# Sort phase of the GNN edge kernel: the place reduction moved to ScalarE, the low record product moved to VectorE, and the record and scratch buffers rearranged

A Trainium2 kernel in raw Bass, reviewed for correctness before it was run.

## The reference

~~~python
import numpy as np
import jax
import jax.numpy as jnp
def _softmax(x, axis=-1):
    return jax.nn.softmax(x, axis=axis)
def _gelu(x):
    return jax.nn.gelu(x, approximate=True)
def _silu(x):
    return jax.nn.silu(x)
def _sigmoid(x):
    return jax.nn.sigmoid(x)
def _layernorm(x, axis=-1, eps=1e-05):
    m = jnp.mean(x, axis=axis, keepdims=True)
    v = jnp.var(x, axis=axis, keepdims=True)
    return (x - m) / jnp.sqrt(v + eps)
def _scatter_add(tgt, idx, src, axis=0):
    return tgt.at[idx].add(src)
def _segment_sum(src, seg, n):
    return jax.ops.segment_sum(src, seg, n)
kernel_name = 'mk_gnn_resnorm_d1_gnn_r8_3e2c7a'
def setup_inputs(seed: int=0):
    np.random.seed(seed)
    _w = jnp.asarray
    def _rec_inputs():
        import jax
        import jax.numpy as jnp
        _gk = jax.random.key(seed)
        x = -0.000202 + 1 * jax.random.normal(jax.random.fold_in(_gk, 1), (12500, 128), jnp.float32)
        _s = jax.random.randint(jax.random.fold_in(_gk, 2), (200000,), 0, 12500, jnp.int32)
        _d = jax.random.randint(jax.random.fold_in(_gk, 3), (200000,), 0, 12500, jnp.int32)
        _loop = jnp.arange(12500, dtype=jnp.int32)
        src = jnp.concatenate([_s, _d, _loop])
        dst = jnp.concatenate([_d, _s, _loop])
        _o = jnp.argsort(dst, stable=True)
        src = src[_o]
        dst = dst[_o]
        return (x, src, dst)
    x, src, dst = _rec_inputs()
    def _L0_gnn_setup():
        import jax, jax.numpy as jnp
        import numpy as np
        N_NODES = 6250
        N_EDGES = 100000
        DIM = 128
        ATTN_DIM = 64
        key = jax.random.key(seed)
        ks = jax.random.split(key, 8)
        X = jax.random.normal(ks[0], (N_NODES, DIM), dtype=jnp.float32)
        edge_index = jax.random.randint(ks[1], (2, N_EDGES), 0, N_NODES, dtype=jnp.int64)
        s = 1.0 / np.sqrt(DIM)
        sa = 1.0 / np.sqrt(ATTN_DIM)
        Wq = jax.random.uniform(ks[2], (DIM, ATTN_DIM), jnp.float32, -s, s)
        Wk = jax.random.uniform(ks[3], (DIM, ATTN_DIM), jnp.float32, -s, s)
        Wphi = jax.random.uniform(ks[4], (ATTN_DIM,), jnp.float32, -sa, sa)
        Wy_w = jax.random.uniform(ks[5], (DIM, DIM), jnp.float32, -s, s)
        Wy_b = jax.random.uniform(ks[6], (DIM,), jnp.float32, -s, s)
        We = jax.random.uniform(ks[7], (ATTN_DIM, DIM), jnp.float32, -sa, sa)
        return {'X': X, 'edge_index': edge_index, 'Wq': Wq, 'Wk': Wk, 'Wphi': Wphi, 'Wy_w': Wy_w, 'Wy_b': Wy_b, 'We': We}
    _L0_gnn_all = _L0_gnn_setup()
    _L0_gnn_in = {k: v for k, v in _L0_gnn_all.items() if k in ('Wq', 'Wk', 'Wphi', 'Wy_w', 'Wy_b', 'We')}
    del _L0_gnn_all
    return {'x': x, 'src': src, 'dst': dst, 'L0_gnn_Wq': _L0_gnn_in['Wq'], 'L0_gnn_Wk': _L0_gnn_in['Wk'], 'L0_gnn_Wphi': _L0_gnn_in['Wphi'], 'L0_gnn_Wy_w': _L0_gnn_in['Wy_w'], 'L0_gnn_Wy_b': _L0_gnn_in['Wy_b'], 'L0_gnn_We': _L0_gnn_in['We']}
def reference(x, src, dst, L0_gnn_Wq, L0_gnn_Wk, L0_gnn_Wphi, L0_gnn_Wy_w, L0_gnn_Wy_b, L0_gnn_We):
    import jax
    import jax.numpy as jnp
    def _L0_gnn_ref(X, edge_index, Wq, Wk, Wphi, Wy_w, Wy_b, We):
        import jax, jax.numpy as jnp
        import numpy as np
        N_NODES = 6250
        N_EDGES = 100000
        DIM = 128
        ATTN_DIM = 64
        N = X.shape[0]
        src, dst = (edge_index[0], edge_index[1])
        q = (X @ Wq)[src]
        k = (X @ Wk)[dst]
        e = jnp.tanh(q + k)
        scores = e @ Wphi
        scores = scores - jnp.max(scores)
        exp_scores = jnp.exp(scores)
        denom = jax.ops.segment_sum(exp_scores, src, num_segments=N)
        alpha = exp_scores / (denom[src] + 1e-09)
        vy = (X @ Wy_w + Wy_b)[dst]
        ve = e @ We
        msg = alpha[:, None] * (vy + ve)
        out = jax.ops.segment_sum(msg, src, num_segments=N)
        return out
    edge_index = jnp.stack([src, dst])
    x = _layernorm(x + _L0_gnn_ref(x, edge_index, L0_gnn_Wq, L0_gnn_Wk, L0_gnn_Wphi, L0_gnn_Wy_w, L0_gnn_Wy_b, L0_gnn_We), axis=-1)
    return x
_drawn_inputs = setup_inputs
def setup_inputs(seed=0):
    import zlib
    import numpy as np
    out = dict(_drawn_inputs(seed))
    spreads = {}
    factors = {}
    for name, (base, spread) in spreads.items():
        noise = np.random.default_rng([zlib.crc32(name.encode()), seed]).standard_normal(out[name].shape)
        drawn = base * np.exp(spread * noise) if base else spread * noise
        out[name] = jnp.asarray(drawn.astype(out[name].dtype))
    for name, factor in factors.items():
        out[name] = (out[name] * factor).astype(out[name].dtype)
    return out
~~~

## The kernel before

This version passed the check below.

Parts that the change does not touch are left out, as marked.

~~~python
import concourse.bass as bass
from concourse import mybir
from contextlib import ExitStack
PARTS = 128
COLS = 64
UNIT = 16
QUAD = 4
UNITS_PER_ROW = COLS // UNIT
CHUNK = 16
SORT_CHUNK = 28
QUADS_PER_CHUNK = CHUNK // QUAD
LOOSE_BOUND = 30.0
FAR = 65536.0
ENGINES = ("sync", "gpsimd", "vector", "scalar", "tensor")
class Line:
    def __init__(self, engine, sem):
        self.engine, self.sem, self.n = engine, sem, 0
    def after(self):
        if self.n:
            self.engine.wait_ge(self.sem, self.n)
    def did(self, made):
        made.then_inc(self.sem, 1)
        self.n += 1
def gnn_program(nc, x, src, dst, Wq, Wk, Wphi, Wy_w, Wy_b, We, out):
    f32, i32, u32 = mybir.dt.float32, mybir.dt.int32, mybir.dt.uint32
    bf16, f16 = mybir.dt.bfloat16, mybir.dt.float16
    ALU, ACT, AX = mybir.AluOpType, mybir.ActivationFunctionType, mybir.AxisListType
    N, D = x.shape
    E = src.shape[0]
    A = Wq.shape[1]
    NB = -(-N // PARTS)
    LAST = N - (NB - 1) * PARTS
    NT = -(-E // PARTS)
    EW = E // PARTS
    EREST = E - EW * PARTS
    ROW = A + D
    SUMS = D + A + 1
    SLOT = ROW + A + 1
    PB = 4
    assert PB * NB <= 512
    TPG = min(NT, (PARTS * COLS - NB * (UNIT - 1)) // PARTS // PB * PB)
    NG = -(-NT // TPG)
    g_tiles = [min(TPG, NT - g * TPG) for g in range(NG)]
    GAP = UNIT - 1 + PARTS - 1
    max_tiles = (E + NB * GAP) // PARTS
    NTS = -(-max_tiles // CHUNK) * CHUNK
    NQD = NTS // QUAD
    LIST = NTS * PARTS
    MAPC = 32
    assert NTS <= PARTS * MAPC and N + 1 < 1 << 14 and NB * (UNIT - 1) < PARTS * COLS // 2
    NBL = 8
    NBH = -(-NB // NBL)
    assert TPG * NBL <= 512
    GB = 4
    NE = NB + 1
    UPG = PARTS * UNITS_PER_ROW
    NQ = -(-NB // GB)
    XR = 4
    TX = 4
    MANY = 1 << 20
    NHC = -(-TPG // SORT_CHUNK)
    assert SORT_CHUNK % PB == 0
    QUADS = SORT_CHUNK // PB
    UNIT_BITS, TILE_BITS = UNIT.bit_length() - 1, PARTS.bit_length() - 1
    assert UNIT == 1 << UNIT_BITS and PARTS == 1 << TILE_BITS
    table = nc.dram_tensor("table", (N + 1, ROW), f32).ap()
    slist = nc.dram_tensor("sorted_list", (LIST + PARTS * COLS, 1), i32).ap()
    lolist = nc.dram_tensor("src_in_block_list", (NTS, PARTS), bf16).ap()
    ctx = ExitStack()
    def sb(where, name, shape, dt):
        return where.enter_context(nc.sbuf_tensor(name, shape, dt))
    def sem(name):
        return ctx.enter_context(nc.semaphore(name))
    with ctx:
        bank = [ctx.enter_context(nc.psum_tensor(f"bank{i}", [PARTS, 512], f32)) for i in range(8)]
        row1 = sb(ctx, "row_1_to_128", [PARTS, PARTS], f32)
        part = sb(ctx, "partition_number", [PARTS, 1], f32)
        identf = sb(ctx, "identity_f32", [PARTS, PARTS], f32)
        identb = sb(ctx, "identity_bf16", [PARTS, PARTS], bf16)
        before = sb(ctx, "before", [PARTS, PARTS], bf16)
        before_far = sb(ctx, "before_far", [PARTS, PARTS], bf16)
        ones = sb(ctx, "ones", [PARTS, PARTS], bf16)
        wkq = sb(ctx, "wk_wq", [D, 2 * A], f32)
        wy = sb(ctx, "wy", [D, D], f32)
        web = sb(ctx, "we_bias", [A + 1, D], f32)
        phi = sb(ctx, "phi", [PARTS, A], f32)
        row0 = sb(ctx, "table_row_0", [1, ROW], f32)
        stat = sb(ctx, "stat", [PARTS, 8], f32)
        BOUND, NSHIFT, RMAX, GMAX, EPS9, TMP = (stat[:, i:i + 1] for i in range(6))
        passes = sb(ctx, "passes", [1, 1], i32)
        used = sb(ctx, "tiles_used", [1, 1], i32)
        q3 = sb(ctx, "q_parts", [PARTS, NB * 3 * A], bf16)
        bmap = sb(ctx, "tile_blocks", [PARTS, 2, MAPC], i32)
        q3v = q3[:, :].rearrange("p (b s f) -> p b s f", s=3, f=A)
        fences = {k: sem(f"fence_{k}") for k in ENGINES}
        def fence(e, name, n):
            e.drain().then_inc(fences[name], 1)
            for other in ENGINES:
                if other != name:
                    e.wait_ge(fences[other], n)
        def spread(col, n, m):
            return col.rearrange("p (a m) -> p a m", a=1).to_broadcast([PARTS, n, m])
        sort, early = ExitStack(), ExitStack()
        blk = sb(sort, "edge_block", [PARTS, NT], bf16)
        rec_hi = sb(sort, "record_high", [PARTS, NT], f16)
        rec_lo = sb(sort, "record_low", [PARTS, NT], f32)
        rowbc = sb(sort, "row_0_to_nb_chunk", [PARTS, QUADS, NB, PB], bf16)
        row1s = sb(sort, "row_1_to_128_sort_chunk", [PARTS, QUADS, PARTS, PB], bf16)
        row1t = sb(sort, "row_1_to_cols_sort_chunk", [PARTS, QUADS, COLS, PB], bf16)
        sortd = sb(sort, "sorted_groups", [PARTS, NG, COLS], i32)
        dest = sb(sort, "unit_destinations", [PARTS, NG * UNITS_PER_ROW], i32)
        base = sb(sort, "base_parts", [PARTS, 2, NG, NB], bf16)
        counted = ExitStack()
        counts = sb(counted, "tile_block_counts", [PARTS, NG, NBH * NBL], bf16)
        srcs = sb(early, "src_edges", [PARTS, NT], i32)
        dsts = sb(early, "dst_edges", [PARTS, NT], i32)
        blk_hi = sb(early, "edge_block_high", [PARTS, NT], bf16)
        blk_lo = sb(early, "edge_block_low", [PARTS, NT], bf16)
        hoth = sb(early, "block_high_onehots", [PARTS, 3, NBH, TPG], bf16)
        hotl = sb(early, "block_low_onehots", [PARTS, 3, NBL, TPG], bf16)
        rowt = sb(early, "row_0_to_nbh_tiles", [PARTS, max(NBH, NBL), TPG], bf16)
        tiles_of = sb(early, "tile_counts", [NBH, 2, TPG * NBL], bf16)
        xin = sb(early, "x_in", [PARTS, XR, GB, D], f32)
        xT = sb(early, "xT", [PARTS, 2, GB * PARTS], f32)
        kst = sb(early, "k_and_q", [PARTS, XR, GB, 2 * A], f32)
        rest = sb(early, "q_rest", [PARTS, 2, GB, A], f32)
        ZU = max(z for z in range(1, 129) if LIST // PARTS % z == 0)
        zeros = sb(early, "zero_records", [PARTS, ZU], i32)
        tmp = sortd[:, :, :].rearrange("p g e -> p (g e)")[:, 0:NT]
        high = rec_lo[:, :].bitcast(i32)
        edges_loaded, pads_set, weights_loaded = sem("edges_loaded"), sem("pads_set"), sem("weights_loaded")
        iotas_made, consts_made, row0_made, row0_stored = sem("iotas_made"), sem("consts_made"), sem("row0_made"), sem("row0_stored")
        zeros_made, list_zeroed, table_x_stored = sem("zeros_made"), sem("list_zeroed"), sem("table_x_stored")
        rows_made, vector_line = sem("rows_made"), sem("vector_line")
        block_int, block_made, high_int, high_made = sem("block_int"), sem("block_made"), sem("high_int"), sem("high_made")
        dst_scaled, rec_hi_int, rec_lo_int = sem("dst_scaled"), sem("rec_hi_int"), sem("rec_lo_int")
        x_loaded = [sem(f"x_loaded_{i}") for i in range(XR)]
        k_stored = [sem(f"k_stored_{i}") for i in range(XR)]
        x_padded, x_turned, xT_made, kq_made, kst_made = sem("x_padded"), sem("x_turned"), sem("xT_made"), sem("kq_made"), sem("kst_made")
        q0_made, rest_made, q1_made, q2_made = sem("q0_made"), sem("rest_made"), sem("q1_made"), sem("q2_made")
        hots_made, tiles_counted, tiles_out = sem("hots_made"), sem("tiles_counted"), sem("tiles_out")
        counts_turned, counts_out = sem("counts_turned"), sem("counts_out")
        COUNT, TURNED = [bank[4], bank[5]], [bank[6], bank[7]]
        GPS = -(-NG // (NQ + XR + 2))
        STEPS = max(-(-(NG + 3) // GPS), NQ + XR + 2)
# ... lines 146 to 153 left out
        def sync_early(e):
            for n_, (t_, a_) in enumerate(((srcs, src), (dsts, dst))):
                e.dma_start(t_[:, 0:EW], a_[0:EW * PARTS].rearrange("(p c) -> p c", p=PARTS)).then_inc(edges_loaded, 16)
                if EREST:
                    e.wait_ge(pads_set, 1)
                    e.dma_start(t_[0:EREST, EW:NT], a_[EW * PARTS:E].rearrange("(p c) -> p c", c=1)).then_inc(edges_loaded, 16)
            e.dma_start(wkq[:, 0:A], Wk).then_inc(weights_loaded, 16)
            e.dma_start(wkq[:, A:2 * A], Wq).then_inc(weights_loaded, 16)
# ... lines 162 to 182 left out
        def gpsimd_early(e):
            e.iota(row1[:, :], [[1, PARTS]], base=1, channel_multiplier=0, allow_small_or_imprecise_dtypes=True).then_inc(iotas_made, 1)
            e.iota(part[:, :], [[0, 1]], base=1, channel_multiplier=1, allow_small_or_imprecise_dtypes=True).then_inc(iotas_made, 1)
            e.memset(zeros[:, :], 0).then_inc(zeros_made, 1)
            e.iota(rowt[:, :, :], [[1, max(NBH, NBL)], [0, TPG]], base=0, channel_multiplier=0,
# ... lines 188 to 190 left out
            e.iota(row1s[:, :, :, :], [[0, QUADS], [1, PARTS], [0, PB]], base=1, channel_multiplier=0,
                   allow_small_or_imprecise_dtypes=True)
            e.iota(row1t[:, :, :, :], [[0, QUADS], [1, COLS], [0, PB]], base=1, channel_multiplier=0,
                   allow_small_or_imprecise_dtypes=True)
        ALL_EDGES = 16 * (4 if EREST else 2)
        def vector_early(e, line):
            if EREST:
                e.memset(srcs[:, EW:NT], MANY)
                e.memset(dsts[:, EW:NT], 0).then_inc(pads_set, 1)
            e.wait_ge(iotas_made, 2)
            line.did(e.tensor_scalar(identf[:, :], row1[:, :], part[:, :], None, ALU.is_equal))
            line.did(e.tensor_scalar(identb[:, :], row1[:, :], part[:, :], None, ALU.is_equal))
            line.did(e.tensor_scalar(before[:, :], row1[:, :], part[:, :], None, ALU.is_gt))
            line.after()
            line.did(e.scalar_tensor_tensor(before_far[:, :], identf[:, :], FAR, before[:, :], ALU.mult, ALU.add))
            line.did(e.memset(ones[:, :], 1.0))
            e.wait_ge(weights_loaded, 96)
            line.did(e.tensor_reduce(BOUND, phi[:, :], AX.X, ALU.add, apply_absolute_value=True))
            line.after()
            line.did(e.tensor_scalar(NSHIFT, BOUND, -1.0, None, ALU.mult))
            line.after()
            e.tensor_scalar(passes[:, :], BOUND[0:1, :], LOOSE_BOUND, 1.0, ALU.is_ge, ALU.add).then_inc(consts_made, 1)
            line.did(e.memset(row0[:, :], 0.0))
            line.after()
            line.did(e.tensor_scalar(row0[:, 0:A], phi[0:1, :], 0.0, 60.0, ALU.is_lt, ALU.mult))
            line.after()
            e.tensor_scalar(row0[:, 0:A], row0[:, 0:A], -30.0, None, ALU.add).then_inc(row0_made, 1)
            S_, D_ = srcs[:, :], dsts[:, :]
            e.wait_ge(edges_loaded, ALL_EDGES)
            e.tensor_scalar(tmp, S_, 7, None, ALU.logical_shift_right).then_inc(block_int, 1)
            e.wait_ge(block_int, 1)
            e.tensor_scalar(high, tmp, NBL.bit_length() - 1, None, ALU.logical_shift_right).then_inc(high_int, 1)
            e.wait_ge(high_int, 1)
            e.wait_ge(block_made, 1)
# ... lines 225 to 267 left out
        def scalar_early(e):
# ... lines 269 to 271 left out
            e.wait_ge(block_int, 1)
            e.activation(blk[:, :], tmp, ACT.Copy).then_inc(block_made, 1)
            e.wait_ge(high_int, 1)
            e.activation(blk_hi[:, :], high, ACT.Copy).then_inc(high_made, 1)
            e.wait_ge(edges_loaded, ALL_EDGES)
            e.activation(dsts[:, :], dsts[:, :], ACT.Copy, scale=256.0, bias=257.0).then_inc(dst_scaled, 1)
            e.wait_ge(rec_hi_int, 1)
            e.activation(rec_hi[:, :], tmp, ACT.Copy)
# ... lines 280 to 282 left out
            for i in range(STEPS):
                k = i - (XR - 1)
                if 0 <= k < NQ:
                    n = q_split(k)[1]
                    e.wait_ge(x_turned, k + 1)
                    if k >= 2:
                        e.wait_ge(kq_made, k - 1)
                    e.activation(xT[:, k % 2, 0:n * PARTS], bank[k % 2][:, 0:n * PARTS], ACT.Copy).then_inc(xT_made, 1)
                k = i - XR
                if 0 <= k < NQ:
# ... lines 293 to 295 left out
                    if k >= XR:
                        e.wait_ge(k_stored[k % XR], x_loads(k - XR))
                        e.wait_ge(rest_made, k - XR + 1)
                        e.wait_ge(q0_made, k - XR + 1)
                    e.activation(kst[:, k % XR, 0:n, :], kq, ACT.Copy).then_inc(kst_made, 1)
                    e.wait_ge(kst_made, k + 1)
                    for w0, w, r in [(0, whole, PARTS)] * (whole > 0) + [(whole, 1, LAST)] * (whole < n):
                        r0 = 1 + (b0 + w0) * PARTS
                        e.dma_start(table[r0:r0 + (w - 1) * PARTS + r, 0:A].rearrange("(b p) f -> p b f", p=r),
                                    kst[0:r, k % XR, w0:w0 + w, 0:A]).then_inc(k_stored[k % XR], 16)
                    e.activation(q3v[:, b0:b0 + n, 0, :], kst[:, k % XR, 0:n, A:2 * A], ACT.Copy).then_inc(q0_made, 1)
                k = i - (XR + 1)
                if 0 <= k < NQ:
                    b0, n, _ = q_split(k)
                    e.wait_ge(rest_made, k + 1)
                    e.activation(q3v[:, b0:b0 + n, 1, :], rest[:, k % 2, 0:n, :], ACT.Copy).then_inc(q1_made, 1)
                for j in range(i * GPS, (i + 1) * GPS):
                    g = j - 3
                    if 0 <= g < NG:
                        T = g_tiles[g]
# ... lines 316 to 318 left out
                        e.activation(counts[0:T, g, :].rearrange("t (h l) -> t h l", l=NBL),
                                     TURNED[g % 2][0:T, 0:NBL * NBH].rearrange("t (l h) -> t h l", h=NBH), ACT.Copy).then_inc(counts_out, 1)
                    g = j - 1
                    if 0 <= g < NG:
                        T = g_tiles[g]
                        e.wait_ge(tiles_counted, g + 1)
                        if g >= 2:
                            e.wait_ge(counts_turned, g - 1)
                        e.activation(tiles_of[:, g % 2, 0:T * NBL], COUNT[g % 2][0:NBH, 0:T * NBL], ACT.Copy).then_inc(tiles_out, 1)
                if 1 <= i <= TX:
                    table_x(i - 1)
# ... lines 330 to 336 left out
        def tensor_early(e):
            e.wait_ge(consts_made, 1)
            for i in range(STEPS):
# ... lines 340 to 360 left out
                for j in range(i * GPS, (i + 1) * GPS):
                    g = j - 3
                    if 0 <= g < NG:
                        T = g_tiles[g]
# ... lines 365 to 372 left out
                    if 0 <= g < NG:
                        T, C = g_tiles[g], COUNT[g % 2]
# ... lines 375 to 400 left out
        TOTS, BASES = [bank[6], bank[0]], [bank[7], bank[1]]
        COLB, TOTROW, TOT, BASE = bank[4], bank[5], bank[6], bank[7]
        GH = 512 // (2 * UNITS_PER_ROW)
        DEST = bank[0:4]
# ... lines 405 to 410 left out
        PLANS = [(n, g0, min(PB, NG - g0)) for n, g0 in enumerate(range(0, NG, PB))]
# ... lines 412 to 414 left out
        def gpsimd_plan(e):
            e.iota(unit_row[:, :], [[1, UPG]], base=0, channel_multiplier=0, allow_small_or_imprecise_dtypes=True).then_inc(numbers_made, 1)
            e.iota(unit_no[:, :], [[UNIT, UNITS_PER_ROW]], base=0, channel_multiplier=COLS,
                   allow_small_or_imprecise_dtypes=True).then_inc(numbers_made, 1)
            e.iota(tile_no[:, :], [[1, MAPC]], base=0, channel_multiplier=MAPC, allow_small_or_imprecise_dtypes=True).then_inc(numbers_made, 1)
        def scalar_plan(e):
            for n, g0, m in PLANS:
                k = n % 2
                e.wait_ge(totals_sum, n + 1)
                if n >= 2:
                    e.wait_ge(starts_made, n - 1)
                e.activation(toti[:, k, 0:m, :], v3(TOTS[k], m), ACT.Copy, bias=float(UNIT - 1)).then_inc(totals_out, 1)
                e.wait_ge(base_split, n + 1)
                e.activation(base[0:TPG, :, g0:g0 + m, :], basei[0:TPG, k, 1:3, 0:m, :], ACT.Copy).then_inc(base_out, 1)
        def tensor_plan(e):
            for n, g0, m in PLANS:
                k = n % 2
                flat_c = counts[0:TPG, g0:g0 + m, 0:NB]
                if n >= 2:
                    e.wait_ge(totals_out, n - 1)
                e.matmul(TOTS[k][:, 0:m * NB], ones[0:TPG, :], flat_c, start=True, stop=True).then_inc(totals_sum, 1)
                if n >= 2:
                    e.wait_ge(base_int_made, n - 1)
                e.matmul(BASES[k][0:TPG, 0:m * NB], before[0:TPG, 0:TPG], flat_c, start=True, stop=True).then_inc(bases_sum, 1)
            e.wait_ge(starts_made, len(PLANS))
            e.wait_ge(base_out, len(PLANS))
            for g in range(NG):
                e.matmul(COLB[0:NE, g:g + 1], starts[0:1, g, :], ones[0:1, 0:1], start=True, stop=True)
# ... lines 443 to 457 left out
        def vector_plan(e, line):
            e.memset(starts[:, :, 0:1], 0.0).then_inc(starts_zeroed, 1)
            e.wait_ge(starts_zeroed, 1)
            for n, g0, m in PLANS:
# ... lines 462 to 472 left out
                e.scalar_tensor_tensor(basei[0:TPG, k, 0, 0:m, :], starts[0:TPG, g0:g0 + m, 0:NB], float(UNIT), v3(BASES[k][0:TPG, :], m),
                                       ALU.mult, ALU.add).then_inc(base_int_made, 1)
                e.wait_ge(base_int_made, n + 1)
                e.tensor_scalar(basei[0:TPG, k, 1, 0:m, :], basei[0:TPG, k, 0, 0:m, :], -PARTS, None, ALU.bitwise_and)
                e.tensor_scalar(basei[0:TPG, k, 2, 0:m, :], basei[0:TPG, k, 0, 0:m, :], PARTS - 1, None, ALU.bitwise_and).then_inc(base_split, 1)
            e.wait_ge(cols_turned, 1)
            line.did(e.tensor_copy(cstart[0:NE], COLB[0:NE, 0:NG]))
# ... lines 480 to 547 left out
        counted.close()
        late = ExitStack()
        hot = sb(late, "block_onehots", [PARTS, 2, NHC, QUADS, NB, PB], bf16)
        hotr = sb(late, "row_onehots", [PARTS, 2, QUADS, PARTS, PB], bf16)
        hotc = sb(late, "col_onehots", [PARTS, 2, QUADS, COLS, PB], bf16)
        recc = sb(late, "col_records", [PARTS, 2, 2, QUADS, COLS, PB], f16)
        FLATS = 2
        flat = sb(late, "base_parts_flat", [2, FLATS, TPG, NB], bf16)
        pos = sb(late, "places", [PARTS, 2, TPG], f32)
        posi = sb(late, "places_int", [PARTS, TPG], i32)
        prc = sb(late, "place_row_col_int", [PARTS, 2, TPG], i32)
        prow = sb(late, "place_row", [PARTS, 2, TPG], bf16)
        pcol = sb(late, "place_col", [PARTS, 2, TPG], bf16)
        shi = sb(late, "record_high_out", [PARTS, COLS], f32)
        PL, OUTP = [bank[0], bank[1], bank[2], bank[3], bank[4], bank[7]], [bank[5], bank[6]]
        flat_loaded = [sem(f"base_flat_loaded_{i}") for i in range(FLATS)]
        hots_ready, placed, places_reduced, places_split = sem("block_onehots_made"), sem("placed"), sem("places_reduced"), sem("places_split")
        cols_made, high_records, low_records = sem("col_onehots_made"), sem("high_records_made"), sem("low_records_made")
        records_added, high_out, group_merged, units_moved = sem("records_added"), sem("high_out"), sem("group_merged"), sem("units_moved")
        def chunks_in(g):
            return -(-g_tiles[g] // SORT_CHUNK)
        def pieces(m):
            return [p_ for p_ in ((0, m // PB, PB), (m // PB, 1, m % PB)) if p_[1] and p_[2]]
        def quads_of(col, q, nq, w, n):
            if nq == 1:
                return col[:, q * PB:q * PB + w].rearrange("p (q a j) -> p q a j", q=1, a=1).to_broadcast([PARTS, 1, n, w])
            return col[:, q * PB:(q + nq) * PB].rearrange("p (q a j) -> p q a j", a=1, j=PB).to_broadcast([PARTS, nq, n, w])
        def chunk_no(g, c):
            return sum(chunks_in(k) for k in range(g)) + c
        def batches(g, c):
            end = min(g_tiles[g], (c + 1) * SORT_CHUNK)
            return [(t0, min(PB, end - t0)) for t0 in range(c * SORT_CHUNK, end, PB)]
        batch_no, batches_to, n_b = {}, [], 0
# ... lines 581 to 610 left out
        def sync_sort(e):
            for g in range(NG):
                if g >= FLATS:
                    e.wait_ge(placed, batches_to[g - FLATS])
                for part_ in range(2):
                    e.dma_start(flat[part_:part_ + 1, g % FLATS, 0:g_tiles[g], :], base[0:g_tiles[g], part_, g, :]).then_inc(flat_loaded[g % FLATS], 16)
            for r in range(min(FLATS, NG)):
                e.wait_ge(flat_loaded[r], 32 * len(range(r, NG, FLATS)))
        def vector_sort(e, line):
            for what, g, c in sort_steps():
# ... lines 621 to 625 left out
                if what == "records":
                    if n >= 2:
                        e.wait_ge(records_added, n - 1)
                    e.wait_ge(places_split, g + 1)
                    for q, nq, w in pieces(m):
                        made = e.tensor_tensor(hotc[:, k, q:q + nq, :, 0:w], quads_of(pcol[:, g % 2, cols], q, nq, w, COLS),
                                               row1t[:, q:q + nq, :, 0:w], ALU.is_equal)
                    made.then_inc(cols_made, 1)
                    for q, nq, w in pieces(m):
                        e.tensor_tensor(hotr[:, k, q:q + nq, :, 0:w], quads_of(prow[:, g % 2, cols], q, nq, w, PARTS),
                                        row1s[:, q:q + nq, :, 0:w], ALU.is_equal)
                    e.wait_ge(cols_made, n + 1)
                    for q, nq, w in pieces(m):
                        made = e.tensor_tensor(recc[:, k, 0, q:q + nq, :, 0:w], hotc[:, k, q:q + nq, :, 0:w],
                                               quads_of(rec_hi[:, a:a + m], q, nq, w, COLS), ALU.mult)
                    made.then_inc(high_records, 1)
                elif what == "place":
                    if g >= 2:
                        e.wait_ge(places_split, g - 1)
                    for t0, mt in batches(g, c):
                        b = batch_no[g, t0]
                        e.wait_ge(placed, b + 1)
                        e.tensor_reduce(pos[:, g % 2, t0:t0 + mt], PL[b % len(PL)][:, 0:mt * NB].rearrange("p (t b) -> p t b", b=NB),
                                        AX.X, ALU.max).then_inc(places_reduced, 1)
                elif what == "hot":
                    if g >= 2:
                        t0, mt = batches(g - 2, c)[-1]
                        e.wait_ge(placed, batch_no[g - 2, t0] + 1)
                    for q, nq, w in pieces(m):
                        made = e.tensor_tensor(hot[:, g % 2, c, q:q + nq, :, 0:w], quads_of(blk[:, a:a + m], q, nq, w, NB),
                                               rowbc[:, q:q + nq, :, 0:w], ALU.is_equal)
                    made.then_inc(hots_ready, 1)
                elif what == "merge":
                    e.wait_ge(high_out, g + 1)
                    e.tensor_tensor(sortd[:, g, :], shi[:, :], OUTP[g % 2][:, COLS:2 * COLS], ALU.add).then_inc(group_merged, 1)
                elif what == "split":
                    T = g_tiles[g]
                    e.wait_ge(places_reduced, batches_to[g])
                    line.did(e.tensor_scalar(posi[:, 0:T], pos[:, g % 2, 0:T], -FAR, None, ALU.add))
                    line.after()
                    line.did(e.tensor_scalar(prc[:, 0, 0:T], posi[:, 0:T], COLS.bit_length() - 1, None, ALU.arith_shift_right))
                    line.did(e.tensor_scalar(prc[:, 1, 0:T], posi[:, 0:T], COLS - 1, None, ALU.bitwise_and))
                    line.after()
                    line.did(e.tensor_scalar(prow[:, g % 2, 0:T], prc[:, 0, 0:T], 1.0, None, ALU.add))
                    e.tensor_scalar(pcol[:, g % 2, 0:T], prc[:, 1, 0:T], 1.0, None, ALU.add).then_inc(places_split, 1)
        def scalar_sort(e):
            for what, g, c in sort_steps():
                m = min(SORT_CHUNK, g_tiles[g] - c * SORT_CHUNK)
                a = g * TPG + c * SORT_CHUNK
                n = chunk_no(g, c)
                k = n % 2
                if what == "records":
                    e.wait_ge(cols_made, n + 1)
                    if n >= 2:
                        e.wait_ge(records_added, n - 1)
                    for t in range(m):
                        made = e.activation(recc[:, k, 1, t // PB, :, t % PB], hotc[:, k, t // PB, :, t % PB], ACT.Copy, scale=rec_lo[:, a + t:a + t + 1])
                    made.then_inc(low_records, 1)
                elif what == "add" and c == chunks_in(g) - 1:
                    e.wait_ge(records_added, n + 1)
                    if g >= 1:
                        e.wait_ge(group_merged, g)
                    e.activation(shi[:, :], OUTP[g % 2][:, 0:COLS], ACT.Copy, scale=2048.0).then_inc(high_out, 1)
        def tensor_sort(e):
            for what, g, c in sort_steps():
                n = chunk_no(g, c)
                k = n % 2
                if what == "place":
                    if c == 0:
                        e.wait_ge(flat_loaded[g % FLATS], 32 * (g // FLATS + 1))
                    e.wait_ge(hots_ready, n + 1)
                    for t0, mt in batches(g, c):
                        b = batch_no[g, t0]
                        o = PL[b % len(PL)][:, 0:mt * NB]
                        if b >= len(PL):
                            e.wait_ge(places_reduced, b - len(PL) + 1)
                        h0 = t0 - c * SORT_CHUNK
                        e.matmul(o, ones[0:2, :], flat[:, g % FLATS, t0:t0 + mt, :], start=True, stop=False)
                        e.matmul(o, before_far[:, :], hot[:, g % 2, c, h0 // PB, :, 0:mt].rearrange("p b t -> p t b"), start=False, stop=True).then_inc(placed, 1)
                elif what == "add":
                    T, O = g_tiles[g], OUTP[g % 2]
                    e.wait_ge(high_records, n + 1)
                    e.wait_ge(low_records, n + 1)
                    if g >= 2:
                        e.wait_ge(group_merged, g - 1)
                    for t in range(min(SORT_CHUNK, T - c * SORT_CHUNK)):
                        made = e.matmul(O[:, 0:2 * COLS], hotr[:, k, t // PB, :, t % PB], recc[:, k, :, t // PB, :, t % PB], start=c + t == 0, stop=c * SORT_CHUNK + t == T - 1)
                    made.then_inc(records_added, 1)
        def gpsimd_sort(e):
            for g in range(NG):
                e.wait_ge(group_merged, g + 1)
                if g:
                    e.wait_ge(units_moved, 16 * UNITS_PER_ROW * g)
                for j in range(UNITS_PER_ROW):
                    o = g * UNITS_PER_ROW + j
# ... lines 721 to 731 left out
        RING, LOB = 5, 3
# ... lines 733 to 745 left out
        NR = -(-NTS // PARTS)
        rw, rrest = NTS // PARTS, NTS % PARTS
        half = NR // 2 * PARTS
        LB = [bank[4], bank[5], bank[6], bank[7]]
        LOADS = list(range(0, NR, 4))
# ... lines 751 to 754 left out
        def sync_lists(e):
            flat = slist[0:LIST, :].rearrange("(t a) u -> t (a u)", a=PARTS)
            if rrest:
                e.wait_ge(rows_cleared, 1)
                e.dma_start(rows_sb[0:rrest, rw * PARTS:NR * PARTS].bitcast(i32), flat[rw * PARTS:NTS, :]).then_inc(list_loaded, 16)
            if rw:
                e.dma_start(rows_sb[:, 0:rw * PARTS].rearrange("p (k e) -> p k e", e=PARTS).bitcast(i32),
# ... lines 762 to 770 left out
        LIST_DMAS = 16 * ((rrest > 0) + (rw > 0))
        def list_width(i):
            return min(min(4, NR - i) * PARTS, NTS - i * PARTS)
        def vector_lists(e, line):
            if rrest:
                e.memset(rows_sb[:, rw * PARTS:NR * PARTS], 0.0).then_inc(rows_cleared, 1)
            e.wait_ge(list_loaded, LIST_DMAS)
            e.tensor_scalar(lows_i, rows_sb.bitcast(i32), 255, None, ALU.bitwise_and).then_inc(lows_masked, 1)
            e.wait_ge(lows_masked, 1)
            e.tensor_copy(rows_sb[:, half:], rows_sb[:, half:].bitcast(i32)).then_inc(rows_float_vector, 1)
            for n, i in enumerate(LOADS):
                if n % 2 == 0:
                    w = list_width(i)
                    e.wait_ge(list_turned, n + 1)
                    e.tensor_copy(vi[:, i * PARTS:i * PARTS + w], LB[n % 4][:, 0:w]).then_inc(list_out_vector, 1)
            e.wait_ge(list_out_vector, (len(LOADS) + 1) // 2)
            e.wait_ge(list_out_scalar, len(LOADS) // 2)
            line.did(e.tensor_scalar(gidx[:, :], vi, 8, None, ALU.logical_shift_right))
            line.after()
# ... lines 790 to 796 left out
        def scalar_lists(e):
            e.wait_ge(list_loaded, LIST_DMAS)
            e.wait_ge(lows_masked, 1)
            if half:
                e.activation(rows_sb[:, 0:half], rows_sb[:, 0:half].bitcast(i32), ACT.Copy).then_inc(rows_float_scalar, 1)
            for n, i in enumerate(LOADS):
                if n % 2:
                    w = list_width(i)
                    e.wait_ge(list_turned, n + 1)
                    e.activation(vi[:, i * PARTS:i * PARTS + w], LB[n % 4][:, 0:w], ACT.Copy).then_inc(list_out_scalar, 1)
            e.activation(lows_b[:, 0:NR * PARTS], lows_i, ACT.Copy).then_inc(lows_made, 1)
            e.wait_ge(table_x_stored, 16 * TX)
        def tensor_lists(e):
# ... lines 810 to 834 left out
        QK, SM = [bank[0], bank[1]], [bank[4], bank[5], bank[6], bank[7]]
        H3 = NB * SUMS // 3
        NC = NTS // CHUNK
        SURE = min(NC, -(-NT // CHUNK))
        TAIL = 5
# ... lines 840 to 912 left out
        def scalar_steps(e, first, end, limit):
            for step in range(first, end):
# ... lines 915 to 920 left out
                if 0 <= q < limit:
                    c = q // QUADS_PER_CHUNK
                    e.wait_ge(scored, q + 1)
                    e.activation(wexp[:, q % 3, :], score[:, q * QUAD:(q + 1) * QUAD], ACT.Exp, bias=NSHIFT).then_inc(weights_made, 1)
                    e.wait_ge(weights_made, q + 1)
                    e.wait_ge(onehots_made, c + 1)
# ... lines 927 to 931 left out
        def vector_steps(e, regs, first, end, limit):
# ... lines 933 to 937 left out
            for step in range(first, end):
# ... lines 939 to 959 left out
                if 0 <= q < limit:
                    r, k = q % RING, q % 2
                    e.wait_ge(tanh_made, q + 1)
                    if q >= 2:
                        e.wait_ge(scored, q - 1)
                    e.tensor_tensor(ephi[:, k], slot[:, r, :, ROW:ROW + A], spread(phi[:, :], QUAD, A), ALU.mult).then_inc(times_phi, 1)
                    e.wait_ge(times_phi, q + 1)
                    e.tensor_reduce(score[:, q * QUAD:(q + 1) * QUAD], ephi[:, k], AX.X, ALU.add).then_inc(scored, 1)
                q = step - 4
                if 0 <= q < limit:
# ... lines 970 to 1000 left out
        FB = 2
        FX, FR, FO = 4, 6, 3
# ... lines 1003 to 1016 left out
        TT, NUM = [bank[0], bank[1]], [bank[2], bank[3]]
        TE = A + 1
        NF = -(-NB // FB)
        FLAG = 7
# ... lines 1021 to 1026 left out
        def sync_final(e):
# ... lines 1028 to 1050 left out
            for r in range(min(FO, NF)):
                e.wait_ge(out_stored[r], f_dmas(max(i for i in range(r, NF, FO)), FO))
        def tensor_final(e):
            for step in range(NF + FLAG):
# ... lines 1055 to 1074 left out
        def scalar_final(e):
            for step in range(NF + FLAG):
                i = step - 2
                if 0 <= i < NF:
# ... lines 1079 to 1083 left out
                    e.activation(tT[:, s, 0:n, 0, :], ttv[:, :, 0, :], ACT.Copy)
                    e.activation(tT[0:TE, s, 0:n, 1, :], ttv[0:TE, :, 1, :], ACT.Copy).then_inc(sumsT_made, 1)
                i = step - 5
                if 0 <= i < NF:
# ... lines 1088 to 1090 left out
                    if i >= FR:
                        e.wait_ge(inverted, i - FR + 1)
                    e.activation(sd[:, r, 0, 0:n], mvar[:, r, 0:n, 1], ACT.Sqrt, bias=TMP).then_inc(deviations, 1)
                i = step - 7
                if 0 <= i < NF:
# ... lines 1096 to 1102 left out
        def vector_final(e, line):
            line.did(e.tensor_scalar(rden[:, :], sv[:, :, SUMS - 1], EPS9, None, ALU.add))
            line.after()
            line.did(e.reciprocal(rden[:, :], rden[:, :]))
            e.memset(TMP, 1e-5).then_inc(eps_set, 1)
            line.after()
            for step in range(NF + FLAG):
# ... lines 1110 to 1143 left out
                if 0 <= i < NF:
                    n, r = f_split(i)[1], i % FR
                    e.wait_ge(inverted, i + 1)
                    e.scalar_tensor_tensor(sd[:, r, 2, 0:n], mvar[:, r, 0:n, 0], -1.0, sd[:, r, 1, 0:n], ALU.mult, ALU.mult).then_inc(shifts_made, 1)
                i = step - 4
                if 0 <= i < NF:
# ... lines 1150 to 1179 left out
        def _(e):
# ... lines 1181 to 1189 left out
            with e.Fori(0, rounds):
                in_parts(e, lambda first, end, limit: gpsimd_steps(e, first, end, limit), used_tiles, lambda end: gpsimd_landed(e, end))
                over(e, "gpsimd")
                e.wait_ge(row_max, 1)
                e.partition_all_reduce(GMAX, RMAX, PARTS, bass.bass_isa.ReduceOp.max).then_inc(core_max, 1)
                e.dma_reset()
                next_pass(e, "gpsimd")
        @block.vector
        def _(e):
# ... lines 1199 to 1209 left out
            with e.Fori(0, rounds):
                in_parts(e, lambda first, end, limit: vector_steps(e, regs, first, end, limit), used_tiles, None)
                over(e, "vector")
                e.tensor_reduce(RMAX, score[:, :], AX.X, ALU.max).then_inc(row_max, 1)
                e.wait_ge(shift_made, 1)
                e.tensor_scalar(EPS9, TMP, 1e-9, None, ALU.mult)
# ... lines 1216 to 1220 left out
        def _(e):
# ... lines 1222 to 1230 left out
            with e.Fori(0, rounds):
                in_parts(e, lambda first, end, limit: scalar_steps(e, first, end, limit), used_tiles, None)
                over(e, "scalar")
                e.wait_ge(core_max, 1)
                e.activation(TMP, GMAX, ACT.Exp, bias=NSHIFT).then_inc(shift_made, 1)
                next_pass(e, "scalar")
            scalar_final(e)
# ... lines 1238 to 1256 left out
_INS = ["x", "src", "dst", "L0_gnn_Wq", "L0_gnn_Wk", "L0_gnn_Wphi", "L0_gnn_Wy_w", "L0_gnn_Wy_b", "L0_gnn_We"]
def kernel(**inputs):
# ... lines 1259 to 1263 left out
    for name in _INS:
        a = np.ascontiguousarray(inputs[name])
        arrays[f"in_{name}"] = a
        args.append(nc.dram_tensor(f"in_{name}", a.shape, mybir.dt.from_np(a.dtype), kind="ExternalInput").ap())
    shape = arrays["in_x"].shape
    args.append(nc.dram_tensor("out", shape, mybir.dt.float32, kind="ExternalOutput").ap())
# ... lines 1270 to 1273 left out
~~~

## The change

The change rebalances the sort phase between VectorE and ScalarE. Finding each edge's place, formerly a VectorE max over the blocks in PSUM, becomes a ScalarE Relu that keeps only the block carrying FAR and sums it through the accumulator output. The low half of each record becomes f16, so one VectorE form builds both halves and replaces up to 28 small ScalarE activations per chunk. The integer scratch that shared memory with `rec_lo` moves into `base`, which is not needed until the plan phase.

~~~diff
--- before.py
+++ after.py
@@ -85,9 +85,9 @@
         web = sb(ctx, "we_bias", [A + 1, D], f32)
         phi = sb(ctx, "phi", [PARTS, A], f32)
         row0 = sb(ctx, "table_row_0", [1, ROW], f32)
         stat = sb(ctx, "stat", [PARTS, 8], f32)
-        BOUND, NSHIFT, RMAX, GMAX, EPS9, TMP = (stat[:, i:i + 1] for i in range(6))
+        BOUND, NSHIFT, RMAX, GMAX, EPS9, TMP, NEAR = (stat[:, i:i + 1] for i in range(7))
         passes = sb(ctx, "passes", [1, 1], i32)
         used = sb(ctx, "tiles_used", [1, 1], i32)
         q3 = sb(ctx, "q_parts", [PARTS, NB * 3 * A], bf16)
         bmap = sb(ctx, "tile_blocks", [PARTS, 2, MAPC], i32)
@@ -102,9 +102,9 @@
             return col.rearrange("p (a m) -> p a m", a=1).to_broadcast([PARTS, n, m])
         sort, early = ExitStack(), ExitStack()
         blk = sb(sort, "edge_block", [PARTS, NT], bf16)
         rec_hi = sb(sort, "record_high", [PARTS, NT], f16)
-        rec_lo = sb(sort, "record_low", [PARTS, NT], f32)
+        rec_lo = sb(sort, "record_low", [PARTS, NT], f16)
         rowbc = sb(sort, "row_0_to_nb_chunk", [PARTS, QUADS, NB, PB], bf16)
         row1s = sb(sort, "row_1_to_128_sort_chunk", [PARTS, QUADS, PARTS, PB], bf16)
         row1t = sb(sort, "row_1_to_cols_sort_chunk", [PARTS, QUADS, COLS, PB], bf16)
         sortd = sb(sort, "sorted_groups", [PARTS, NG, COLS], i32)
@@ -125,10 +125,10 @@
         kst = sb(early, "k_and_q", [PARTS, XR, GB, 2 * A], f32)
         rest = sb(early, "q_rest", [PARTS, 2, GB, A], f32)
         ZU = max(z for z in range(1, 129) if LIST // PARTS % z == 0)
         zeros = sb(early, "zero_records", [PARTS, ZU], i32)
+        high = base[:, :, :, :].rearrange("p s g b -> p (s g b)").bitcast(i32)[:, 0:NT]
         tmp = sortd[:, :, :].rearrange("p g e -> p (g e)")[:, 0:NT]
-        high = rec_lo[:, :].bitcast(i32)
         edges_loaded, pads_set, weights_loaded = sem("edges_loaded"), sem("pads_set"), sem("weights_loaded")
         iotas_made, consts_made, row0_made, row0_stored = sem("iotas_made"), sem("consts_made"), sem("row0_made"), sem("row0_stored")
         zeros_made, list_zeroed, table_x_stored = sem("zeros_made"), sem("list_zeroed"), sem("table_x_stored")
         rows_made, vector_line = sem("rows_made"), sem("vector_line")
@@ -203,8 +203,9 @@
             line.did(e.tensor_scalar(before[:, :], row1[:, :], part[:, :], None, ALU.is_gt))
             line.after()
             line.did(e.scalar_tensor_tensor(before_far[:, :], identf[:, :], FAR, before[:, :], ALU.mult, ALU.add))
             line.did(e.memset(ones[:, :], 1.0))
+            line.did(e.memset(NEAR, 1.0 - FAR))
             e.wait_ge(weights_loaded, 96)
             line.did(e.tensor_reduce(BOUND, phi[:, :], AX.X, ALU.add, apply_absolute_value=True))
             line.after()
             line.did(e.tensor_scalar(NSHIFT, BOUND, -1.0, None, ALU.mult))
@@ -557,13 +558,14 @@
         posi = sb(late, "places_int", [PARTS, TPG], i32)
         prc = sb(late, "place_row_col_int", [PARTS, 2, TPG], i32)
         prow = sb(late, "place_row", [PARTS, 2, TPG], bf16)
         pcol = sb(late, "place_col", [PARTS, 2, TPG], bf16)
+        past_far = sb(late, "places_past_far", [PARTS, PB, NB], bf16)
         shi = sb(late, "record_high_out", [PARTS, COLS], f32)
         PL, OUTP = [bank[0], bank[1], bank[2], bank[3], bank[4], bank[7]], [bank[5], bank[6]]
         flat_loaded = [sem(f"base_flat_loaded_{i}") for i in range(FLATS)]
         hots_ready, placed, places_reduced, places_split = sem("block_onehots_made"), sem("placed"), sem("places_reduced"), sem("places_split")
-        cols_made, high_records, low_records = sem("col_onehots_made"), sem("high_records_made"), sem("low_records_made")
+        cols_made, records_made = sem("col_onehots_made"), sem("records_made")
         records_added, high_out, group_merged, units_moved = sem("records_added"), sem("high_out"), sem("group_merged"), sem("units_moved")
         def chunks_in(g):
             return -(-g_tiles[g] // SORT_CHUNK)
         def pieces(m):
@@ -634,20 +636,13 @@
                     for q, nq, w in pieces(m):
                         e.tensor_tensor(hotr[:, k, q:q + nq, :, 0:w], quads_of(prow[:, g % 2, cols], q, nq, w, PARTS),
                                         row1s[:, q:q + nq, :, 0:w], ALU.is_equal)
                     e.wait_ge(cols_made, n + 1)
-                    for q, nq, w in pieces(m):
-                        made = e.tensor_tensor(recc[:, k, 0, q:q + nq, :, 0:w], hotc[:, k, q:q + nq, :, 0:w],
-                                               quads_of(rec_hi[:, a:a + m], q, nq, w, COLS), ALU.mult)
-                    made.then_inc(high_records, 1)
-                elif what == "place":
-                    if g >= 2:
-                        e.wait_ge(places_split, g - 1)
-                    for t0, mt in batches(g, c):
-                        b = batch_no[g, t0]
-                        e.wait_ge(placed, b + 1)
-                        e.tensor_reduce(pos[:, g % 2, t0:t0 + mt], PL[b % len(PL)][:, 0:mt * NB].rearrange("p (t b) -> p t b", b=NB),
-                                        AX.X, ALU.max).then_inc(places_reduced, 1)
+                    for part_, rec in enumerate((rec_hi, rec_lo)):
+                        for q, nq, w in pieces(m):
+                            made = e.tensor_tensor(recc[:, k, part_, q:q + nq, :, 0:w], hotc[:, k, q:q + nq, :, 0:w],
+                                                   quads_of(rec[:, a:a + m], q, nq, w, COLS), ALU.mult)
+                    made.then_inc(records_made, 1)
                 elif what == "hot":
                     if g >= 2:
                         t0, mt = batches(g - 2, c)[-1]
                         e.wait_ge(placed, batch_no[g - 2, t0] + 1)
@@ -660,28 +655,28 @@
                     e.tensor_tensor(sortd[:, g, :], shi[:, :], OUTP[g % 2][:, COLS:2 * COLS], ALU.add).then_inc(group_merged, 1)
                 elif what == "split":
                     T = g_tiles[g]
                     e.wait_ge(places_reduced, batches_to[g])
-                    line.did(e.tensor_scalar(posi[:, 0:T], pos[:, g % 2, 0:T], -FAR, None, ALU.add))
+                    line.did(e.tensor_scalar(posi[:, 0:T], pos[:, g % 2, 0:T], -1.0, None, ALU.add))
                     line.after()
                     line.did(e.tensor_scalar(prc[:, 0, 0:T], posi[:, 0:T], COLS.bit_length() - 1, None, ALU.arith_shift_right))
                     line.did(e.tensor_scalar(prc[:, 1, 0:T], posi[:, 0:T], COLS - 1, None, ALU.bitwise_and))
                     line.after()
                     line.did(e.tensor_scalar(prow[:, g % 2, 0:T], prc[:, 0, 0:T], 1.0, None, ALU.add))
                     e.tensor_scalar(pcol[:, g % 2, 0:T], prc[:, 1, 0:T], 1.0, None, ALU.add).then_inc(places_split, 1)
         def scalar_sort(e):
             for what, g, c in sort_steps():
-                m = min(SORT_CHUNK, g_tiles[g] - c * SORT_CHUNK)
-                a = g * TPG + c * SORT_CHUNK
                 n = chunk_no(g, c)
-                k = n % 2
-                if what == "records":
-                    e.wait_ge(cols_made, n + 1)
-                    if n >= 2:
-                        e.wait_ge(records_added, n - 1)
-                    for t in range(m):
-                        made = e.activation(recc[:, k, 1, t // PB, :, t % PB], hotc[:, k, t // PB, :, t % PB], ACT.Copy, scale=rec_lo[:, a + t:a + t + 1])
-                    made.then_inc(low_records, 1)
+                if what == "place":
+                    if g >= 2:
+                        e.wait_ge(places_split, g - 1)
+                    for t0, mt in batches(g, c):
+                        b = batch_no[g, t0]
+                        e.wait_ge(placed, b + 1)
+                        for j in range(mt):
+                            made = e.activation(past_far[:, j, :], PL[b % len(PL)][:, j * NB:(j + 1) * NB], ACT.Relu, bias=NEAR,
+                                                accum_out=pos[:, g % 2, t0 + j:t0 + j + 1])
+                        made.then_inc(places_reduced, 1)
                 elif what == "add" and c == chunks_in(g) - 1:
                     e.wait_ge(records_added, n + 1)
                     if g >= 1:
                         e.wait_ge(group_merged, g)
@@ -703,10 +698,9 @@
                         e.matmul(o, ones[0:2, :], flat[:, g % FLATS, t0:t0 + mt, :], start=True, stop=False)
                         e.matmul(o, before_far[:, :], hot[:, g % 2, c, h0 // PB, :, 0:mt].rearrange("p b t -> p t b"), start=False, stop=True).then_inc(placed, 1)
                 elif what == "add":
                     T, O = g_tiles[g], OUTP[g % 2]
-                    e.wait_ge(high_records, n + 1)
-                    e.wait_ge(low_records, n + 1)
+                    e.wait_ge(records_made, n + 1)
                     if g >= 2:
                         e.wait_ge(group_merged, g - 1)
                     for t in range(min(SORT_CHUNK, T - c * SORT_CHUNK)):
                         made = e.matmul(O[:, 0:2 * COLS], hotr[:, k, t // PB, :, t % PB], recc[:, k, :, t // PB, :, t % PB], start=c + t == 0, stop=c * SORT_CHUNK + t == T - 1)
~~~

## The check

The check is the build for the chip, then a run in the instruction-level simulator with its race detector on. The run must end, and the outputs must be finite and agree with the reference within bounds. The ways it can end:

A. it passes
B. a data race: two accesses to the same memory (SBUF, PSUM or DRAM) that nothing orders, a PSUM bank conflict among them
C. a semaphore race: a wait that different increments can meet, or an increment or clear that is not ordered with a wait and can change what the wait sees
D. deadlock or hang: instructions wait on each other for ever, whether the build finds the cycle, the simulator stops, or the run times out
E. NaN or inf turns up in an output or on the way
F. wrong values: finite, but they differ from the reference by more than the check allows
G. a read of memory that was never written or still holds another tile's data, or an access out of bounds
H. the build refuses the kernel: no space, an operand or instruction that the hardware rules do not allow, or a check of the builder such as low-precision accumulation
I. the chip stops the program with an error

## The review, before the run

Sizes: NB=98, NT=3223, TPG=52, NG=62 (last group 51 tiles), SORT_CHUNK=28, PB=4, and six PSUM banks in `PL`.

**Place arithmetic.** A PSUM element holds the base, plus the number of earlier edges in that block, plus 65536 for the edge's own block. All of this is exact: FAR and the base parts fit bf16, and the sum is fp32. With `NEAR` = -65535, the own block gives place+1, at least 1. Any other block is at most about 8192-65535, so Relu gives 0. The sum is place+1 and `-1.0` restores the place. The accumulator adds fp32 results (the Trainium skill, "ScalarE activation tables"), so the bf16 `past_far` costs no precision. `pos` is fp32.

**Pad edges.** MANY>>7 = 8192 matches no block, so `pos`=0 and `posi`=-1. The shift gives -1 and `prow`=0, while `row1s` starts at 1, so the row one-hot is zero. `pcol`=64 matches a column, but the zero row cancels it.

**Records.** Shifted dst is at most 12500·256 plus a small part. The merge scale of 2048 implies a high part near 1562 and a low part of at most 2047. Both are exact in f16. `recc` was already f16.

**`high` inside `base`.** 2·62·98 bf16 values make 6076 int32 words, and NT needs 3223. `base` is next written in `scalar_plan`, after the early phase. Plan buffers also follow early ones, so a fence should separate them, though that code is not shown. The size-changing `bitcast` is a small build risk.

**`NEAR`.** Column 6 of the eight in `stat`, written early and read after fences.

**PSUM.** ScalarE reads `PL[b % 6]` after `e.wait_ge(placed, b + 1)`. TensorE rewrites the bank after `e.wait_ge(places_reduced, b - len(PL) + 1)`. There is still one increment per batch, on the last activation, and ScalarE finishes in order. `OUTP` banks 5 and 6 keep their old guards.

**`pos`.** ScalarE writes slot g%2 after `places_split` reaches g-1, so the split of g-2 has read it. VectorE reads after `places_reduced` reaches `batches_to[g]`. Only columns 0:T are read and all are written.

**`records_made`.** One increment per chunk, on the final low-part product. The `hotr` and high-part writes precede it on VectorE. TensorE waits for n+1. Reuse of `hotc`, `hotr` and `recc` at n-2 is held by `records_added`. ScalarE no longer touches `hotc` or `recc`.

**Deadlock.** VectorE, ScalarE and TensorE walk the same `sort_steps()`. TensorE place waits for hot and for ScalarE batches six earlier. ScalarE place waits for the split of g-2. Add waits for records. Moving place to ScalarE adds no edge to a later step, provided the unseen sequence satisfied the old VectorE order.

**Space.** `rec_lo` saves 6446 bytes per partition and `past_far` adds 784.

**Least trusted place: `past_far`.** It has four slots indexed by j, and batch b+1 rewrites the slots of batch b. `placed` does not order these: TensorE only waits for the reduction six batches back, so batches b-5 to b have no semaphore path between their writes. They are all on ScalarE, nothing reads the buffer, and ScalarE is strict FIFO, so the final bytes cannot matter. The open question is whether the detector accepts a same-engine write after write. The kernel elsewhere guards such cases: `line.after()` stands between `memset(row0)` and the overwrite of `row0[:, 0:A]`. However, several of its own-engine waits are redundant under in-order completion (`scored` for `ephi`, `q0_made` for `kst`), so they may be habit. Accumulating matmuls to the same PSUM bytes already run without waits, though TensorE may be a special case.

The values and counts close. The scratch overwrite is the one suspicion that stays open, and program order on one FIFO engine is the likelier reading.

Chances: A 52%, B 33%, C 1%, D 2%, E 1%, F 4%, G 2%, H 4%, I 1%.

Forecast: A.

## The result

The version failed with a data race.

~~~text
RaceCondition: Single-core race (core 0)
WRITE(places_past_far) without proper synchronization with prior op WRITE(places_past_far) which is Activation instruction #293, but this WRITE is only synchronized with Activation instructions through #292.
Prior Instruction I-53667 : ACT Activation wait:S[placed]>=1 out=[dt.bfloat16@places_past_far_set:[[392, 128], [1, 98]], dt.float32@places_set:[[104, 128], [1, 1]]] in=[dt.float32@bank0_set:[[512, 128], [1, 98]], dt.float32@stat_set+6:[[8, 128], [1, 1]], 1, 0] func=ActivationFunctionType.Relu 
Current Instruction I-53672 : ACT Activation wait:S[placed]>=2 out=[dt.bfloat16@places_past_far_set:[[392, 128], [1, 98]], dt.float32@places_set+4:[[104, 128], [1, 1]]] in=[dt.float32@bank1_set:[[512, 128], [1, 98]], dt.float32@stat_set+6:[[8, 128], [1, 1]], 1, 0] func=ActivationFunctionType.Relu 
~~~

## The repair

A later version passed the same check. Against the failing version:

~~~diff
--- before.py
+++ after.py
@@ -553,19 +553,19 @@
         hotc = sb(late, "col_onehots", [PARTS, 2, QUADS, COLS, PB], bf16)
         recc = sb(late, "col_records", [PARTS, 2, 2, QUADS, COLS, PB], f16)
         FLATS = 2
         flat = sb(late, "base_parts_flat", [2, FLATS, TPG, NB], bf16)
         pos = sb(late, "places", [PARTS, 2, TPG], f32)
         posi = sb(late, "places_int", [PARTS, TPG], i32)
         prc = sb(late, "place_row_col_int", [PARTS, 2, TPG], i32)
         prow = sb(late, "place_row", [PARTS, 2, TPG], bf16)
         pcol = sb(late, "place_col", [PARTS, 2, TPG], bf16)
-        past_far = sb(late, "places_past_far", [PARTS, PB, NB], bf16)
+        past_far = sb(late, "places_past_far", [PARTS, 3, PB, NB], bf16)
         shi = sb(late, "record_high_out", [PARTS, COLS], f32)
         PL, OUTP = [bank[0], bank[1], bank[2], bank[3], bank[4], bank[7]], [bank[5], bank[6]]
         flat_loaded = [sem(f"base_flat_loaded_{i}") for i in range(FLATS)]
         hots_ready, placed, places_reduced, places_split = sem("block_onehots_made"), sem("placed"), sem("places_reduced"), sem("places_split")
         cols_made, records_made = sem("col_onehots_made"), sem("records_made")
         records_added, high_out, group_merged, units_moved = sem("records_added"), sem("high_out"), sem("group_merged"), sem("units_moved")
         def chunks_in(g):
             return -(-g_tiles[g] // SORT_CHUNK)
         def pieces(m):
@@ -666,20 +666,22 @@
         def scalar_sort(e):
             for what, g, c in sort_steps():
                 n = chunk_no(g, c)
                 if what == "place":
                     if g >= 2:
                         e.wait_ge(places_split, g - 1)
                     for t0, mt in batches(g, c):
                         b = batch_no[g, t0]
                         e.wait_ge(placed, b + 1)
+                        if b >= 3:
+                            e.wait_ge(places_reduced, b - 2)
                         for j in range(mt):
-                            made = e.activation(past_far[:, j, :], PL[b % len(PL)][:, j * NB:(j + 1) * NB], ACT.Relu, bias=NEAR,
+                            made = e.activation(past_far[:, b % 3, j, :], PL[b % len(PL)][:, j * NB:(j + 1) * NB], ACT.Relu, bias=NEAR,
                                                 accum_out=pos[:, g % 2, t0 + j:t0 + j + 1])
                         made.then_inc(places_reduced, 1)
                 elif what == "add" and c == chunks_in(g) - 1:
                     e.wait_ge(records_added, n + 1)
                     if g >= 1:
                         e.wait_ge(group_merged, g)
                     e.activation(shi[:, :], OUTP[g % 2][:, 0:COLS], ACT.Copy, scale=2048.0).then_inc(high_out, 1)
         def tensor_sort(e):
             for what, g, c in sort_steps():
~~~

## Which parts matter

Each of these was run through the same check:

- only the part of the repair at lines 562 to 562 (from `past_far = sb(late, "places_past_far", [PARTS, PB, NB], bf16)`) of the failing version: was refused by the build ("AssertionError: activation free size mismatch: AP[0] has 392 elements per partition, AP[1] has 98 elements per partition /   line 1264, in kernel: gnn_program(nc, *args) /   line 1214, in gnn_program: @block.scalar")
- only the part of the repair at lines 675 to 676 (from `for j in range(mt):`) of the failing version: was refused by the build ("IndexError: too many indices for AP: access pattern is 3-dimensional, but 4 were indexed /   line 1266, in kernel: gnn_program(nc, *args) /   line 1216, in gnn_program: @block.scalar")

## Why

**The fault.** `past_far` has four slots, chosen only by the tile's place in its batch: `e.activation(past_far[:, j, :], PL[b % len(PL)][:, j * NB:(j + 1) * NB], ACT.Relu, bias=NEAR,`. Every batch rewrites the slots of the batch before it, and within a place step nothing makes ScalarE wait for the write of the batch before.

The message can be counted out:
- The row length 392 is PB·NB = 4·98. Both writes start at offset 0, so both are j = 0.
- The prior instruction waits for `S[placed]>=1`, reads bank 0 and puts its sum at column 0 of `places`. That is b = 0.
- The current one waits for `S[placed]>=2`, reads bank 1 and puts its sum at column 4. That is b = 1, t0 = 4.

Both write the same 98 elements of `places_past_far`.

**Why nothing orders them.** The only wait on batch 1's path is `e.wait_ge(placed, b + 1)`. It carries TensorE's progress, and between the batches of one place step TensorE looks back at ScalarE only through `if b >= len(PL):` and `e.wait_ge(places_reduced, b - len(PL) + 1)`. With six banks, batches 0 to 5 have no such wait. From batch 6 on, that wait by itself proves only that batch b-6 and earlier are finished, while the bytes were last written by b-1.

The detector therefore credits the second write with ScalarE instructions "through #292". The prior write is #293.

The `pos` output of the same instruction is sound. Its columns are distinct within a group, and `places_split` guards the reuse of a slot two groups later.

**The repair.** `past_far` gets three batch slots, is indexed by `b % 3`, and a wait is added: `e.wait_ge(places_reduced, b - 2)` for b ≥ 3.
- Slot b % 3 was last written by batch b-3.
- `places_reduced` rises once per batch, on the last activation, so the value b-2 means that batches 0 to b-3 are finished.
- Batches 0, 1 and 2 use fresh slots and need no wait.

The wait is for earlier work of the same engine, so it adds no cycle.

By this count the wait supplies the order and the slots let it reach back three batches instead of one. Three slots without the wait would still leave b = 3 against b = 0 unordered, because `placed` proves nothing about ScalarE's place writes before batch 6 (not run). One set of slots with a wait for `places_reduced` to reach b, for b ≥ 1, should also do (not run). So should six sets indexed by `b % len(PL)`, since the bank handshake already covers b-6 (not run).

The repair gives the writes a real order. No value depended on that order: the diff introduces `past_far`, and its only uses are the allocation and this output.

**What the runs of parts show.** Each half alone was refused by the build, one for a free size of 392 against 98 and the other for four indices on a three-dimensional tensor. They show only that the new shape and the new index belong together. The wait was never tried alone.

**What has nothing to do with it.** The f16 `rec_lo`, `high` inside `base`, `NEAR`, the `-1.0` in the split, and `records_made` are all unchanged in the version that passed.

**Not settled:** whether the failing version's numbers were right.

## On a chip

Probably only the checker objects: the Trainium skill's page "PSUM — Partial Sum Buffer" calls the ScalarE queue strict FIFO, and by the diff nothing reads `past_far`, so whichever write lands last changes no result. This rests on that page and the code; no run on a chip is shown.

## The review in hindsight

The review found the cause and chose another letter. It named `past_far` as the least trusted place, stated that "batches b-5 to b have no semaphore path between their writes", and gave B 33%.

The step that went wrong is "program order on one FIFO engine is the likelier reading". FIFO order and an unread buffer settle whether the bytes matter. They do not settle whether the detector sees an order, and the detector decides this check.

The code pointed the other way. The review cited `line.after()` between `memset(row0)` and the overwrite of `row0[:, 0:A]`, a same-engine write after write, and then called other own-engine waits possible habit. Those waits also guard an engine's reuse of a buffer, there by way of its own earlier read of it: `e.wait_ge(scored, q - 1)` before `ephi[:, k]` is rewritten, and `e.wait_ge(q0_made, k - XR + 1)` before `kst` is.

ScalarE's other reused outputs in this phase had a way back as well. The former low records waited for `records_added`, and `shi` waits for `group_merged`. `past_far` was the one reused output with no consumer, and so had no consumer's signal to wait for. The accumulating matmuls were TensorE evidence, as the review half conceded.

The rest held. The arithmetic of place and records, the reuse of `base`, the counts of `records_made` and the guards on `pos` all survive unchanged in the version that passed.

## What to carry to other kernels

When a reduction moves to an instruction that also writes a full-size output nobody wants, treat that output as a buffer: find its previous writer and the wait that proves it finished. The race detector here did not count program order on ScalarE as order between two writes of the same bytes. A buffer without a reader has no consumer's semaphore to borrow, and a bank handshake orders only as far back as its ring is deep, six batches here. For such an unread scratch, the repair here rotates it and waits on the engine's own completion count for the last writer of the slot; a buffer that is read needs its readers checked too.
